# A change to a kernel

A Trainium2 kernel in Tile. Each change is traced through the code before it is run; then its result is given, and at the end why.

## The inputs

From the reference program:

~~~python
kernel_name = 'mk_sandwich_d1_jaxref_r8_0d89ff'
~~~

The reference program's inputs, by name, type and shape:

~~~text
L0_attn_x: float32 [16, 256, 128]
L0_attn_w_qkv: float32 [128, 384]
L0_attn_w_out: float32 [128, 128]
L0_attn_b_out: float32 [128]
L0_ffn_ln1_w: float32 [2, 128]
L0_ffn_ln1_b: float32 [2, 128]
L0_ffn_ln2_w: float32 [2, 128]
L0_ffn_ln2_b: float32 [2, 128]
L0_ffn_wq: float32 [2, 128, 128]
L0_ffn_wk: float32 [2, 128, 128]
L0_ffn_wv: float32 [2, 128, 128]
L0_ffn_wo: float32 [2, 128, 128]
L0_ffn_bq: float32 [2, 128]
L0_ffn_bk: float32 [2, 128]
L0_ffn_bv: float32 [2, 128]
L0_ffn_bo: float32 [2, 128]
L0_ffn_gate_w: float32 [2, 128, 8]
L0_ffn_gate_b: float32 [2, 8]
L0_ffn_e_w1: float32 [2, 8, 128, 512]
L0_ffn_e_b1: float32 [2, 8, 512]
L0_ffn_e_w2: float32 [2, 8, 512, 128]
L0_ffn_e_b2: float32 [2, 8, 128]
~~~

## The kernel

This version passes the check below. Parts that the changes do not touch are left out, as marked.

~~~python
import math
from contextlib import ExitStack
import concourse.bass as bass
import concourse.tile as tile
from concourse import mybir
from concourse.masks import make_identity
from concourse._compat import with_exitstack
F32 = mybir.dt.float32
F32R = mybir.dt.float32r
BF16 = mybir.dt.bfloat16
I32 = mybir.dt.int32
AF = mybir.ActivationFunctionType
ALU = mybir.AluOpType
AX = mybir.AxisListType
PSUM = bass.MemoryType.PSUM
B, T, D = 16, 256, 128
H, HD = 16, 8
L, E, DFF = 2, 8, 512
P = 128
NF = DFF // P
EPS = 1e-5
SCALE = 1.0 / math.sqrt(HD)
NEG = -(2.0 ** 100)
# ... lines 24 to 39 stand in the diff
    tc: tile.TileContext,
    x: bass.AP,
    vecs: bass.AP,
    rows: bass.AP,
# ... lines 44 to 55 stand in the diff
    nc = tc.nc
    const = ctx.enter_context(tc.tile_pool(name="const", bufs=1))
    work = ctx.enter_context(tc.tile_pool(name="work", bufs=2))
    small = ctx.enter_context(tc.tile_pool(name="small", bufs=4))
    ps_s = ctx.enter_context(tc.tile_pool(name="ps_s", bufs=1, space=PSUM))
    ps_a = ctx.enter_context(tc.tile_pool(name="ps_a", bufs=1, space=PSUM))
    ps_m = ctx.enter_context(tc.tile_pool(name="ps_m", bufs=2, space=PSUM))
    dram = ctx.enter_context(tc.tile_pool(name="dram", bufs=1, space=bass.MemoryType.DRAM))
    z = [const.tile([P, 2, D], F32, name=f"z_{b}") for b in range(B)]
    hT2 = [const.tile([P, 2 * T], F32, name=f"hT2_{g}") for g in range(B // 2)]
# ... lines 66 to 77 stand in the diff
    row = const.tile([P, NROW], F32, name="row")
    nc.scalar.dma_start(wqk_sb[:, 0], wqk[0])
    nc.scalar.dma_start(vec, vecs)
    nc.scalar.dma_start(wvo_sb[:, 0], wvo[0])
    nc.sync.dma_start(row, rows.partition_broadcast(P))
    for a in range(1, 3):
        nc.scalar.dma_start(wqk_sb[:, a], wqk[a])
# ... lines 85 to 92 stand in the diff
    nc.vector.memset(pick, 0.0)
    for a in range(2):
        h = slice(64 * a, 64 * a + 64)
        for u in range(2):
# ... lines 97 to 105 stand in the diff
            out=mask_q[:, c], in_=mask_q[:, c], compare_op=ALU.is_ge, fill=NEG, base=0,
            pattern=[[-1, P]], channel_multiplier=1,
        )
    mask_h = const.tile([P, 4, 64], BF16, name="mask_h")
    for a in range(2):
        h = slice(64 * a, 64 * a + 64)
        nc.gpsimd.tensor_copy(mask_h[h], mask_q[h, :, h])
    NQ = 4
    qk_rows = [const.tile([P, NJ, 2, T], F32R, name=f"qk_rows_{i}") for i in range(NQ)]
    minus = work.tile([2, NJ * T], F32, tag="hl", name="minus", bufs=1)
    nc.vector.memset(minus, -1.0)
    cuts_sb = work.tile([2, 2, T], F32, tag="pT", name="cuts_sb", bufs=4)
    nc.sync.dma_start(cuts_sb, cuts)
    for i in range(NQ):
        nc.vector.memset(qk_rows[i][:, 0:4].bitcast(F32), 0.0)
        nc.gpsimd.memset(qk_rows[i][:, 4:8].bitcast(F32), 0.0)
        for r in range(2):
            o = 64 * r + ROWMAX
            nc.sync.dma_start(
                qk_rows[i][o : o + 2, :, 1].bitcast(F32), minus.rearrange("p (j t) -> p j t", j=NJ)
            )
            o = 64 * r + ROWCUT
            nc.sync.dma_start(
                qk_rows[i][o : o + 9 : 8].rearrange("p j w t -> p j (w t)").bitcast(F32),
                cuts_sb.rearrange("p w t -> p (w t)").unsqueeze(1).to_broadcast([2, NJ, 2 * T]),
            )
    NV = 2
    va = [const.tile([P, 4, H, 32], F32, name=f"va_{i}") for i in range(NV)]
    for v in va:
        nc.gpsimd.memset(v, 0.0)
        for r in range(2):
            nc.gpsimd.memset(v[:, :, 8 * r : 8 * r + 8, 16 * r + 1 : 16 * r + 2], 1.0)
    def stats(mv, src, tag):
        for i in range(mv.shape[1]):
            st = small.tile([P, 6], F32, tag="st", name=f"st_{tag}_{i}")
            nc.vector.bn_stats(st, src[:, i])
            nc.vector.bn_aggr(mv[:, i], st)
    def rsqrt_of(mv, tag):
        n = mv.shape[1]
        rs = small.tile([P, n], F32, tag=f"rs{n}", name=f"rs_{tag}")
        nc.gpsimd.tensor_scalar(rs, mv[:, :, 1], EPS, None, ALU.add)
        nc.gpsimd.tensor_tensor(rs, rs, nhalf[:, 0:n], ALU.pow)
        return rs
    def shift_of(mv, rs, tag):
        n = mv.shape[1]
        sh = small.tile([P, n], F32, tag=f"sh{n}", name=f"sh_{tag}")
        nc.vector.scalar_tensor_tensor(sh, mv[:, :, 0], -1.0, rs, ALU.mult, ALU.mult)
        return sh
    def scaled(dst, src, rs, sh):
        for i in range(src.shape[1]):
            nc.scalar.activation(
                dst[:, i], src[:, i], AF.Identity, bias=sh[:, i : i + 1], scale=rs[:, i : i + 1]
            )
    def normalized(dst, src, tag):
        mv = moments(src.shape[1], tag)
        stats(mv, src, tag)
        rs = rsqrt_of(mv, tag)
        for i in range(src.shape[1]):
            nc.vector.tensor_scalar(
                dst[:, i], src[:, i], mv[:, i, 0:1], rs[:, i : i + 1], ALU.subtract, ALU.mult
            )
    def moments(n, tag):
        return small.tile([P, n, 2], F32, tag=f"mv{n}", name=f"mv_{tag}")
    def transposed(srcs, tag):
        pt = ps_m.tile([P, 4, P], F32, tag="m", name=f"pt_{tag}")
        for i, src in enumerate(srcs):
            nc.tensor.transpose(pt[:, i], src, ident)
        return pt[:, 0 : len(srcs)].rearrange("p i t -> p (i t)")
    TILES = [(None, 0), (0, 0), (0, 2), (None, 4), (0, 4), (0, 6)]
    def scores_max(n, i, mx, tag):
        u, j0 = TILES[n]
        nj = 4 if u is None else 2
        q, k = qk_rows[i % NQ][:, :, 0], qk_rows[i % NQ][:, :, 1]
        sc = ps_s.tile([P, NA, 512], F32, tag="s1", name=f"s1_{tag}")
        s = sc.rearrange("p a (j k) -> p a j k", j=nj)
        for c in range(2):
            for a in range(NA):
                h = slice(64 * a, 64 * a + 64)
                o = 64 * c if u is None else P + 64 * c
                nc.tensor.matmul(
                    s[:, a, :, o : o + 64], pick[h, c], mask_h[h, 0:nj],
                    start=(c == 0), stop=False, skip_group_check=True,
                )
        for j in range(nj):
            for a in range(NA):
                rows_a = slice(64 * a, 64 * a + ROWMAX)
                qs = q[rows_a, j0 + j, 0:P] if u is None else q[rows_a, j0 + j, P:]
                ks = k[rows_a, j0 + j, 0:P] if u is None else k[rows_a, j0 + j]
                nc.tensor.matmul(
                    s[:, a, j], qs, ks, start=False, stop=(j == nj - 1), skip_group_check=True
                )
        nc.vector.tensor_reduce(
            mx[:, 0 if u is None else 1, :, j0 : j0 + nj], s, AX.X, ALU.max
        )
    def scores_exp(n, i, tag):
# ... lines 201 to 203 left out
        sc = ps_s.tile([P, NA, 512], F32, tag="s2", name=f"s2_{tag}")
        s = sc.rearrange("p a (j q) -> p a j q", j=nj)
        for j in range(nj):
            for a in range(NA):
                rows_a = slice(64 * a, 64 * a + ROWMAX + 2)
                ks = k[rows_a, j0 + j, P:] if u is None else k[rows_a, j0 + j, 0:P]
                qs = q[rows_a, j0 + j, P:] if u is None else q[rows_a, j0 + j]
                nc.tensor.matmul(
                    s[:, a, j], ks, qs, start=(j == 0), stop=(j == nj - 1), skip_group_check=True
                )
        pT = work.tile([P, NA, 512], F32, tag="pT", name=f"pT_{tag}", bufs=4)
        nc.scalar.activation(pT, sc, AF.Exp, scale=SCALE)
        p = pT.rearrange("p a (j q) -> p a j q", j=nj)
        for a in range(NA):
            diag = p[:, a, :, 0:P]
            nc.gpsimd.affine_select(
                out=diag, in_=diag, compare_op=ALU.is_ge, fill=0.0, base=0,
                pattern=[[0, nj], [1, P]], channel_multiplier=-1,
            )
        return p
    def weighted(n, b, p, av, first):
# ... lines 225 to 228 left out
        for j in range(nj):
            for a in range(NA):
# ... lines 231 to 233 left out
                nc.tensor.matmul(
                    o[:, P:] if u is None else o, v[:, i, 8 * par + 4 * a + jj % 4], p[:, a, j],
                    start=(c not in first), stop=False, skip_group_check=True,
                )
                first.add(c)
    NT = len(TILES)
    EARLY, MAIN, LATE = 0, 1, 2
    class Plan:
        def __init__(self):
            self.steps = []
        def put(self, slot, fn, phase=LATE):
            self.steps.append((slot, phase, len(self.steps), fn))
        def emit(self):
            with tc.manual_schedule():
                for _, _, _, fn in sorted(self.steps, key=lambda s: s[:3]):
                    fn()
    def plan_norm(plan, slots, src, dst, tag):
        st = {}
        def first():
            st["mv"] = moments(2, tag)
            stats(st["mv"], src(), tag)
        def second():
            st["rs"] = rsqrt_of(st["mv"], tag)
        def third():
            sh = shift_of(st["mv"], st["rs"], tag)
            scaled(dst(), src(), st["rs"], sh)
        plan.put(slots[0], first)
        plan.put(slots[1], second, EARLY)
        plan.put(slots[2], third)
    def plan_pair(plan, i, a, sources, applied, hT_of, done=None):
        s0, g = NT * i, i // 2
        st = {}
        def normed(k):
            if k == 0:
                st["xn"] = work.tile([P, 4, D], F32, tag="xn", name=f"xn_{i}", bufs=1)
            return st["xn"][:, 2 * k : 2 * k + 2]
        def transpose():
            st["pt"] = transposed([st["xn"][:, k] for k in range(4)], f"i{i}")
        def to_hT():
            st["hT"] = work.tile([P, 2 * T], F32, tag="hT", name=f"hT_{i}")
            hT_of(st["hT"], st["pt"])
        def project(w):
            if w == 1:
                st["hl"] = work.tile([P, 4, 2, T], F32, tag="hl", name=f"hl_{i}", bufs=1)
            st["pp"] = ps_m.tile([P, 2, T], F32, tag="p", name=f"pp_{i}_{w}", bufs=1)
            nc.tensor.matmul(st["pp"], wqk_sb[:, a, w], st["hT"], start=True, stop=True)
        def bias(w):
            c = (C_BQ, C_BK)[w] + a
            return vec[:, c : c + 1]
        def high(w):
            nc.scalar.activation(
                st["hl"][:, 2 * w].bitcast(F32R), st["pp"], AF.Identity, bias=bias(w)
            )
        def low(w):
            nc.vector.scalar_tensor_tensor(
                st["hl"][:, 2 * w + 1], st["pp"], bias(w), st["hl"][:, 2 * w],
                ALU.add, ALU.subtract,
            )
        def place(k):
            for n in range(4):
                q, kk = n // 2, 2 + n % 2
                nc.sync.dma_start(
                    qk_rows[(i + k) % NQ][n : P : 8].bitcast(F32),
                    st["hl"][:, q : kk + 1 : kk - q, k],
                )
        def values():
            st["pv"] = ps_m.tile([P, 4, D], F32, tag="m", name=f"pv_{i}")
            for k in range(4):
                nc.tensor.matmul(
                    st["pv"][:, k], st["hT"][:, k * P : (k + 1) * P], wvo_sb[:, a, 0],
# ... lines 304 to 312 left out
        for k in range(2):
            slot = s0 - 34 + 6 * k
            plan_norm(
                plan, (slot, slot + 1, slot + 1), lambda k=k: sources(k), lambda k=k: normed(k),
                f"i{i}_{k}",
            )
            if applied:
                plan.put(s0 - 19 + 6 * k, lambda k=k: applied(k))
        plan.put(s0 - 24, transpose)
        plan.put(s0 - 24, to_hT)
        plan.put(s0 - 22, lambda: project(1))
        plan.put(s0 - 20, lambda: high(1))
        plan.put(s0 - 19, lambda: low(1))
        plan.put(s0 - 18, lambda: project(0))
        plan.put(s0 - 18, lambda: high(0))
        plan.put(s0 - 15, lambda: low(0))
        plan.put(s0 - 15, lambda: place(0))
        plan.put(s0 - 11, lambda: place(1))
        plan.put(s0 - 2, values)
        plan.put(s0 - 1, to_va)
    def plan_sequence(plan, i, a, b, tag, after):
        s0 = NT * i
        st = {}
        first = set()
        def maximum(n):
            if n == 0:
                st["mx"] = small.tile([P, 2, NA, NJ], F32, tag="mx", name=f"mx_{tag}")
            scores_max(n, i, st["mx"], f"{tag}_{n}")
        def transpose_max():
            st["pm"] = ps_m.tile([P, 512], F32, tag="m", name=f"pm_{tag}")
            for u in range(2):
                nc.tensor.transpose(
                    st["pm"][0:H, u * P : (u + 1) * P],
                    st["mx"][:, u].rearrange("p a j -> p (a j)"), ident,
                )
        def high_max():
            st["hi"] = work.tile([H, T], F32R, tag="mhi", name=f"mhi_{tag}")
            nc.scalar.activation(st["hi"], st["pm"][0:H, 0:T], AF.Identity)
        def low_max():
            lo = work.tile([H, T], F32, tag="mlo", name=f"mlo_{tag}")
            hi = st["hi"].bitcast(F32)
            nc.vector.tensor_tensor(lo, st["pm"][0:H, 0:T], hi, ALU.subtract)
            for n, src in enumerate((hi, lo)):
                nc.sync.dma_start(
                    qk_rows[i % NQ][ROWMAX + n : P : 64, :, 0].bitcast(F32), src
                )
        def exps(n):
            if n == 0:
                st["av"] = ps_a.tile([P, 2, T], F32, tag="a", name=f"av_{tag}")
            st["p", n] = scores_exp(n, i, f"{tag}_{n}")
        def evict():
            st["at"] = work.tile([P, 2, T], F32, tag="at", name=f"at_{tag}")
            nc.scalar.copy(st["at"], st["av"])
        def compact():
            st["y"] = work.tile([P, T], F32, tag="y", name=f"y_{tag}")
            st["sums"] = work.tile([P, 32], F32, tag="sums", name=f"sums_{tag}")
            nc.sync.dma_start(st["sums"], st["at"][1:P:16])
            nc.sync.dma_start(st["y"], st["at"][0:P:2])
        def inverse():
            inv = dram.tile([8, 2 * T], F32, tag="inv", name=f"inv_{tag}", bufs=2)
            nc.vector.reciprocal(st["sums"], st["sums"])
            nc.sync.dma_start(inv.rearrange("r (c k) -> (r c) k", k=32), st["sums"])
            st["inv"] = inv
        def spread():
            st["r"] = work.tile([P, T], F32, tag="r", name=f"r_{tag}")
            for t in range(2):
                nc.sync.dma_start(
                    st["r"][t:P:2],
                    st["inv"][:, t * T : (t + 1) * T].unsqueeze(1).to_broadcast([8, HD, T]),
                )
        def divide():
            nc.gpsimd.tensor_tensor(st["y"], st["y"], st["r"], ALU.mult)
        def project_out():
            po = ps_m.tile([P, 512], F32, tag="m", name=f"po_{tag}")
            for k in range(2):
                nc.tensor.matmul(
                    po[:, k * D : (k + 1) * D], st["y"][:, k * P : (k + 1) * P], wvo_sb[:, a, 1],
                    start=True, stop=True,
                )
            st["po"] = po[:, 0 : 2 * D].rearrange("p (k d) -> p k d", k=2)
        def products(n):
            for k in (n, n + 1):
                weighted(k, b, st["p", k], st["av"], first)
        for n in range(NT):
            plan.put(s0 - 10 + n, lambda n=n: maximum(n), MAIN)
            plan.put(s0 + n, lambda n=n: exps(n), MAIN)
        for n in range(0, NT, 2):
            plan.put(s0 + n + 3, lambda n=n: products(n))
        plan.put(s0 - 4, transpose_max)
        plan.put(s0 - 4, high_max)
        plan.put(s0 - 3, low_max)
        plan.put(s0 + 8, evict)
        plan.put(s0 + 8, compact)
        plan.put(s0 + 10, inverse)
        plan.put(s0 + 12, spread)
# ... lines 408 to 463 stand in the diff
            def bias():
                st["x"] = load_x(b, "xr", 2)
                st["ao"] = work.tile([P, 2, D], F32, tag="ao", name=f"ao_{b}")
                bo = row[:, R_BOUT : R_BOUT + D].unsqueeze(1).to_broadcast([P, 2, D])
                nc.vector.tensor_tensor(st["ao"], po(), bo, ALU.add)
            def an():
                st["an"] = work.tile([P, 2, D], F32, tag="an", name=f"an_{b}")
                return st["an"]
            def residual():
                nc.gpsimd.tensor_tensor(st["an"], st["x"], st["an"], ALU.add)
                nc.sync.dma_start(x1_dram[b], st["an"])
            plan.put(s, bias)
            plan_norm(plan, (s + 1, s + 3, s + 3), lambda: st["ao"], an, f"a{b}")
            plan.put(s + 7, residual)
            plan_norm(plan, (s + 9, s + 12, s + 12), lambda: st["an"], lambda: z[b], f"z{b}")
        for g in range(B // 2):
            def source(k, g=g):
                return x0[2 * g + k]
            plan_pair(plan, 2 * g, 0, source, None, lambda dst, pt: nc.scalar.copy(dst, pt))
# ... lines 483 to 489 stand in the diff
        bv = work.tile([P, P], F32, tag="bv", name=f"bv_{l}")
        nc.vector.tensor_scalar(bv, ones, vec[:, C_BV + l : C_BV + l + 1], None, ALU.mult)
        pb = ps_m.tile([P, 512], F32, tag="m", name=f"pbv_{l}")
        nc.tensor.matmul(pb[:, 0:D], bv, wvo_sb[:, 1 + l, 1], start=True, stop=True)
        bo = const.tile([P, D], F32, name=f"bo_{l}")
        o = R_BO + l * D
        nc.vector.tensor_tensor(bo, pb[:, 0:D], row[:, o : o + D], ALU.add)
        def to_hT(dst, pt):
            nc.scalar.activation(
                dst, pt, AF.Identity,
                bias=vec[:, C_LN1B + l : C_LN1B + l + 1], scale=vec[:, C_LN1W + l : C_LN1W + l + 1],
            )
        def after(plan, s, b, po):
            st = {}
            g, k = divmod(b, 2)
            h = hT2[g][:, k * T : (k + 1) * T]
# ... lines 506 to 512 stand in the diff
            def affine():
                nc.scalar.activation(
                    h, st["pt"], AF.Identity,
                    bias=vec[:, C_LN2B + l : C_LN2B + l + 1],
                    scale=vec[:, C_LN2W + l : C_LN2W + l + 1], accum_out=hs[:, b : b + 1],
                )
            plan.put(s, residual)
            plan_norm(plan, (s + 1, s + 3, s + 3), lambda: z[b], zn, f"c{l}_{b}")
            plan.put(s + 4, transpose)
            plan.put(s + 5, affine)
            finish(plan, s + 8, b, h)
        for g in range(B // 2):
            def source(k, g=g):
                return z[2 * g + k]
# ... lines 527 to 535 stand in the diff
            st["pg"] = ps_m.tile([P, 512], F32, tag="m", name=f"pg0_{b}")
            for k in range(2):
                nc.tensor.matmul(
                    st["pg"][:, k * E : (k + 1) * E], h[:, k * P : (k + 1) * P], gw_sb[:, 0],
                    start=True, stop=True,
                )
        def logits():
            gb = row[:, R_GB : R_GB + E].unsqueeze(1).to_broadcast([P, 2, E])
            nc.vector.tensor_tensor(
                lg_tok[:, 2 * b : 2 * b + 2],
                st["pg"][:, 0 : 2 * E].rearrange("p (k e) -> p k e", k=2), gb, ALU.add,
# ... lines 547 to 597 stand in the diff
            st["hb"] = work.tile([P, P], F32, tag="hb", name=f"hb_{b}")
            nc.gpsimd.tensor_scalar(st["hb"], ones, hs[:, b : b + 1], 1.0 / T, ALU.mult, ALU.mult)
        def gate():
            st["pg"] = ps_m.tile([P, 512], F32, tag="m", name=f"pg1_{b}")
            nc.tensor.matmul(st["pg"][:, 0:E], st["hb"], gw_sb[:, 1], start=True, stop=True)
        def logits():
            nc.vector.tensor_tensor(
                lg_seq[:, b], st["pg"][:, 0:E], row[:, R_GB + E : R_GB + 2 * E], ALU.add
            )
        plan.put(s - 2, spread)
        plan.put(s, gate)
        plan.put(s + 1, logits)
# ... lines 610 to 650 stand in the diff
def kernel(**inputs):
    import numpy as np
    import concourse.bacc as bacc
    from concourse.bass_utils import run_bass_kernel_spmd
    a = {k.removeprefix("L0_"): np.asarray(v) for k, v in inputs.items()}
    def ffn(name):
        return a[f"ffn_{name}"]
    w_qkv = a["attn_w_qkv"]
    wq = np.stack([w_qkv[:, 0:D], *ffn("wq")])
    wk = np.stack([w_qkv[:, D : 2 * D], *ffn("wk")])
    wv = np.stack([w_qkv[:, 2 * D :], *ffn("wv")])
    wo = np.stack([a["attn_w_out"], *ffn("wo")])
    qk_order = np.arange(D).reshape(NA, NJ, HD).transpose(0, 2, 1).ravel()
    v_order = np.arange(D).reshape(NA, 2, 4, HD).transpose(1, 0, 2, 3).ravel()
    o_order = np.arange(D).reshape(NA, 2, 2, 2, HD).transpose(0, 3, 1, 4, 2).ravel()
    zero = np.zeros((1, D), np.float32)
    bq = np.concatenate([zero, ffn("bq")])[:, qk_order]
    bk = np.concatenate([zero, ffn("bk")])[:, qk_order]
# ... lines 669 to 682 stand in the diff
        "x": a["attn_x"],
        "vecs": vecs,
        "rows": rows,
# ... lines 686 to 697 stand in the diff
    ins, args = {}, []
    for name, v in arrays.items():
        v = np.ascontiguousarray(v)
        ins[f"in_{name}"] = v
        args.append(
            nc.dram_tensor(f"in_{name}", v.shape, mybir.dt.from_np(v.dtype), kind="ExternalInput").ap()
        )
    args.append(nc.dram_tensor("out_0", (B, T, D), F32, kind="ExternalOutput").ap())
    with tile.TileContext(nc) as tc:
        sandwich_kernel(tc, *args)
    res = run_bass_kernel_spmd(nc, [ins], core_ids=[0])
    return res.results[0]["out_0"]
~~~

## The check

Each version is built for the chip and then run in the instruction-level simulator with its race detector on. The run must end, and the outputs must be finite and agree with the reference within bounds. A version can fail by a data race, a semaphore race, a deadlock, NaN or inf, wrong values, a read of memory that it has not written, or a refusal by the build. The simulator fills memory that was never written with NaN and refuses most reads of bytes that still belong to an earlier tile. Tile gives a tile its slot at its first write; tiles of one tag take their slots in the order in which the code first writes them, while other ready work may be reordered; a deadlock over slots is found when the kernel is built.

## Change 1, to the kernel above

~~~diff
--- before.py
+++ after.py
@@ -24,16 +24,25 @@
 BIG = 3.0e38
 NA, NJ = 2, 8
 ROWMAX, ROWCUT = 60, 4
+TR = 256
+NB = B * T // TR
+NTILE = 2 * B * T // TR + E - 1
 C_LN1W, C_LN1B, C_LN2W, C_LN2B = 0, L, 2 * L, 3 * L
 C_BQ = 4 * L
 C_BK = C_BQ + 1 + L
 C_BV = C_BK + 1 + L
-C_B1 = C_BV + L
-NVEC = C_B1 + E * NF
+NVEC = C_BV + L
 R_BOUT, R_BO = 0, D
 R_GB = R_BO + L * D
 R_IOTA = R_GB + L * E
-NROW = R_IOTA + E
+R_BASE = R_IOTA + E
+R_STEP = R_BASE + E
+R_LESS = R_STEP + NB
+R_TILE = R_LESS + E * E
+NROW = R_TILE + NTILE
+W_2, W_B1 = DFF, 2 * DFF
+W_B2 = W_B1 + NF
+NW = W_B2 + D
 @with_exitstack
 def sandwich_kernel(
     ctx: ExitStack,
@@ -44,12 +53,8 @@
     wqk: bass.AP,
     wvo: bass.AP,
     gw: bass.AP,
-    b2: bass.AP,
-    w1_tok: bass.AP,
-    w2_tok: bass.AP,
-    w1_seq: bass.AP,
-    w2_seq: bass.AP,
-    b1_seq: bass.AP,
+    w_tok: bass.AP,
+    w_seq: bass.AP,
     cuts: bass.AP,
     out: bass.AP,
 ):
@@ -66,12 +71,17 @@
     lg_tok = const.tile([P, 2 * B, E], F32, name="lg_tok")
     lg_seq = const.tile([P, B, E], F32, name="lg_seq")
     hs = const.tile([P, B], F32, name="hs")
+    oh_tok = const.tile([P, 2, 2 * B, E], F32, name="oh_tok")
+    w_tok2 = const.tile([P, 2 * B, 2], F32, name="w_tok2")
+    at_tok = const.tile([P, 2 * B, 2], F32, name="at_tok")
+    x_rows = dram.tile([E * NB * TR, D], F32, name="x_rows")
+    y_rows = dram.tile([NTILE * TR, D], F32, name="y_rows")
     x1_dram = [dram.tile([P, 2, D], F32, name=f"x1_{b}") for b in range(B)]
     def load_x(b, tag, bufs):
         t = work.tile([P, 2, D], F32, tag=tag, name=f"{tag}_{b}", bufs=bufs)
         nc.sync.dma_start(t, x[b].rearrange("(i p) d -> p i d", p=P))
         return t
-    x0 = {b: load_x(b, "x0", 5) for b in range(4)}
+    x0 = {b: load_x(b, "x0", 6) for b in range(4)}
     wqk_sb = const.tile([P, 3, 2, P], F32, name="wqk_sb")
     wvo_sb = const.tile([P, 3, 2, D], F32, name="wvo_sb")
     vec = const.tile([P, NVEC], F32, name="vec")
@@ -85,8 +95,6 @@
         nc.scalar.dma_start(wvo_sb[:, a], wvo[a])
     gw_sb = const.tile([P, L, E], F32, name="gw_sb")
     nc.scalar.dma_start(gw_sb, gw)
-    b2_sb = const.tile([E, L, D], F32, name="b2_sb")
-    nc.scalar.dma_start(b2_sb, b2)
     ident = const.tile([P, P], F32, name="ident")
     make_identity(nc, ident)
     pick = const.tile([P, 2, P], BF16, name="pick")
@@ -97,9 +105,16 @@
             nc.vector.tensor_copy(pick[h, u, 64 * u : 64 * u + 64], ident[h, h])
     ones = const.tile([P, P], F32, name="ones")
     nc.gpsimd.memset(ones, 1.0)
+    before = const.tile([P, P], F32, name="before")
+    nc.gpsimd.affine_select(
+        out=before, in_=ones, compare_op=ALU.is_gt, fill=0.0, base=0, pattern=[[1, P]],
+        channel_multiplier=-1,
+    )
+    zeros = work.tile([P, 8 * D], F32, tag="w", name="zeros", bufs=3)
+    nc.gpsimd.memset(zeros, 0.0)
     nhalf = const.tile([P, 4], F32, name="nhalf")
     nc.gpsimd.memset(nhalf, -0.5)
-    mask_q = const.tile([P, 4, P], BF16, name="mask_q")
+    mask_q = work.tile([P, 4, P], BF16, tag="an", name="mask_q")
     nc.gpsimd.memset(mask_q, 0.0)
     for c in range(4):
         nc.gpsimd.affine_select(
@@ -408,56 +423,41 @@
         plan.put(s0 + 14, divide)
         plan.put(s0 + 16, project_out)
         after(plan, s0 + 16, b, lambda: st["po"])
-    def top2(lg, n, tag):
+    def top2(lg, oh, w, pos, tag):
+        n = lg.shape[1]
         io = row[:, R_IOTA : R_IOTA + E].unsqueeze(1).to_broadcast([P, n, E])
-        def stile(w, name):
-            return small.tile([P, n, w], F32, tag=f"{name}_{n}", name=f"{name}_{tag}", bufs=1)
-        rows_of = work.tile([P, 4, n, E], F32, tag="hl", name=f"top_{tag}", bufs=1)
-        tmp, rest = rows_of[:, 2], rows_of[:, 3]
-        oh, mxs, pos = [], [], stile(2, "pos")
-        src = lg
-        for k in range(2):
-            mk = stile(1, f"mk{k}")
+        st = {}
+        def stile(k, name, width=1):
+            st[name, k] = small.tile(
+                [P, n, width], F32, tag=f"{name}{k}_{n}", name=f"{name}{k}_{tag}", bufs=1
+            )
+            return st[name, k]
+        def largest(k):
+            src = st["rest", 0] if k else lg
+            mk, tmp = stile(k, "mk"), stile(k, "tmp", E)
             nc.vector.tensor_reduce(mk, src, AX.X, ALU.max)
             nc.vector.tensor_tensor(tmp, src, mk.to_broadcast([P, n, E]), ALU.is_equal)
             nc.vector.tensor_tensor(tmp, tmp, io, ALU.mult)
-            nc.vector.tensor_reduce(pos[:, :, k : k + 1], tmp, AX.X, ALU.min)
-            o = rows_of[:, k]
+        def place(k):
+            nc.vector.tensor_reduce(pos[:, :, k : k + 1], st["tmp", k], AX.X, ALU.min)
             nc.vector.tensor_tensor(
-                o, io, pos[:, :, k : k + 1].to_broadcast([P, n, E]), ALU.is_equal
-            )
-            oh.append(o)
-            mxs.append(mk)
+                oh[k], io, pos[:, :, k : k + 1].to_broadcast([P, n, E]), ALU.is_equal
+            )
             if k == 0:
-                src = rest
-                nc.vector.scalar_tensor_tensor(src, o, -BIG, lg, ALU.mult, ALU.add)
-        w = stile(2, "w2")
-        ex = stile(1, "ex")
-        nc.vector.tensor_tensor(ex, mxs[1], mxs[0], ALU.subtract)
-        nc.scalar.activation(ex, ex, AF.Exp)
-        nc.vector.tensor_scalar(w[:, :, 0:1], ex, 1.0, None, ALU.add)
-        nc.vector.reciprocal(w[:, :, 0:1], w[:, :, 0:1])
-        nc.vector.tensor_tensor(w[:, :, 1:2], ex, w[:, :, 0:1], ALU.mult)
-        for k in range(2):
-            nc.vector.tensor_tensor(
-                oh[k], oh[k], w[:, :, k : k + 1].to_broadcast([P, n, E]), ALU.mult
-            )
-        return oh, w, pos
-    def add_b2(l, b, cws, tag):
-        pc = ps_m.tile([P, 512], F32, tag="m", name=f"pc_{tag}")
-        cT = small.tile([E, 2 * P], F32, tag="cT", name=f"cT_{tag}", bufs=2)
-        for i in range(2):
-            nc.tensor.transpose(pc[0:E, i * P : (i + 1) * P], cws[i], ident)
-        nc.vector.tensor_copy(cT, pc[0:E, 0 : 2 * P])
-        pb = ps_m.tile([P, 512], F32, tag="m", name=f"pb_{tag}")
-        for i in range(2):
-            nc.tensor.matmul(
-                pb[:, i * D : (i + 1) * D], cT[:, i * P : (i + 1) * P], b2_sb[:, l],
-                start=True, stop=True,
-            )
-        nc.vector.tensor_tensor(
-            z[b], z[b], pb[:, 0 : 2 * D].rearrange("p (i d) -> p i d", i=2), ALU.add
-        )
+                rest = stile(0, "rest", E)
+                nc.vector.scalar_tensor_tensor(rest, oh[0], -BIG, lg, ALU.mult, ALU.add)
+        def exp():
+            ex = stile(0, "ex")
+            nc.vector.tensor_tensor(ex, st["mk", 1], st["mk", 0], ALU.subtract)
+            nc.scalar.activation(ex, ex, AF.Exp)
+        def weigh():
+            ex = st["ex", 0]
+            nc.vector.tensor_scalar(w[:, :, 0:1], ex, 1.0, None, ALU.add)
+            nc.vector.reciprocal(w[:, :, 0:1], w[:, :, 0:1])
+            nc.vector.tensor_tensor(w[:, :, 1:2], ex, w[:, :, 0:1], ALU.mult)
+        return [
+            lambda: largest(0), lambda: place(0), lambda: largest(1), exp, lambda: place(1), weigh
+        ]
     def attention_0(plan):
         def after(plan, s, b, po):
             st = {}
@@ -483,7 +483,7 @@
             for b in (2 * g, 2 * g + 1):
                 if b + 4 < B:
                     def load(b=b):
-                        x0[b + 4] = load_x(b + 4, "x0", 5)
+                        x0[b + 4] = load_x(b + 4, "x0", 6)
                     plan.put(NT * 2 * g - 26 + 2 * (b % 2), load)
                 plan_sequence(plan, b, 0, b, f"0_{b}", after)
     def layer_attention(plan, l, i0, finish):
@@ -506,7 +506,8 @@
             def residual():
                 nc.vector.tensor_tensor(z[b], z[b], po(), ALU.add)
             def zn():
-                st["zn"] = work.tile([P, 2, D], F32, tag="an", name=f"zn{l}_{b}")
+                st["zn"] = work.tile([P, 2, D], F32, tag="x0", name=f"zn{l}_{b}", bufs=6)
+                zns[b] = st["zn"]
                 return st["zn"]
             def transpose():
                 st["pt"] = transposed([st["zn"][:, k] for k in range(2)], f"c{l}_{b}")
@@ -527,9 +528,32 @@
             def biased(k, g=g):
                 zk = z[2 * g + k]
                 nc.gpsimd.tensor_tensor(zk, zk, bo.unsqueeze(1).to_broadcast([P, 2, D]), ALU.add)
+            if l == 1:
+                for k in range(2):
+                    plan_combine(plan, NT * 2 * g - 40 + 6 * k, 2 * g + k)
             plan_pair(plan, i0 + 2 * g, 1 + l, source, biased, to_hT)
             for b in (2 * g, 2 * g + 1):
                 plan_sequence(plan, i0 + b, 1 + l, b, f"{1 + l}_{b}", after)
+    def plan_combine(plan, s, b):
+        st = {}
+        def gather():
+            st["y"] = work.tile([P, 4, D], F32, tag="w", name=f"yg_{b}", bufs=3)
+            for i in range(4):
+                nc.gpsimd.indirect_dma_start(
+                    st["y"][:, i], None, y_rows,
+                    bass.IndirectOffsetOnAxis(
+                        ap=ix_y[:, 2 * b + i // 2, i % 2 : i % 2 + 1], axis=0
+                    ),
+                )
+        def add():
+            for i in range(4):
+                zt = z[b][:, i // 2]
+                nc.vector.scalar_tensor_tensor(
+                    zt, st["y"][:, i], w_tok2[:, 2 * b + i // 2, i % 2 : i % 2 + 1], zt,
+                    ALU.mult, ALU.add,
+                )
+        plan.put(s, gather)
+        plan.put(s + 4, add)
     def finish_tok(plan, s, b, h):
         st = {}
         def gate():
@@ -547,51 +571,171 @@
             )
         plan.put(s, gate)
         plan.put(s + 1, logits)
+        if b % 2:
+            plan_rows(plan, s + 6, b // 2)
+    taken = [row[:, R_BASE : R_BASE + E]]
+    zns = {}
+    def plan_rows(plan, s, g):
+        n = slice(4 * g, 4 * g + 4)
+        oh = [oh_tok[:, k, n] for k in range(2)]
+        st = {}
+        def pos():
+            st["pos"] = small.tile([P, 4, 2], F32, tag="pos4", name=f"pos_{g}")
+            return st["pos"]
+        steps = top2(lg_tok[:, n], oh, w_tok2[:, n], pos(), f"t{g}")
+        def both():
+            st["m"] = small.tile([P, 4, E], F32, tag="both", name=f"both_{g}", bufs=2)
+            nc.vector.tensor_tensor(st["m"], oh[0], oh[1], ALU.add)
+        def rank():
+            pr = ps_m.tile([P, 512], F32, tag="m", name=f"pr_{g}")
+            st["pr"] = pr[:, 0 : 5 * E].rearrange("p (i e) -> p i e", e=E)
+            nc.tensor.matmul(
+                st["pr"][:, 0:4], before, st["m"], start=True, stop=False, skip_group_check=True
+            )
+            for i in range(4):
+                nc.tensor.matmul(
+                    st["pr"][:, i + 1 :], ones,
+                    st["m"][:, i : i + 1].to_broadcast([P, 4 - i, E]),
+                    start=False, stop=(i == 3), skip_group_check=True,
+                )
+        def address():
+            rk = small.tile([P, 4, E], F32, tag="rk", name=f"rk_{g}", bufs=1)
+            base = taken[0]
+            nc.vector.tensor_tensor(
+                rk, st["pr"][:, 0:4], base.unsqueeze(1).to_broadcast([P, 4, E]), ALU.add
+            )
+            taken[0] = small.tile([P, E], F32, tag="taken", name=f"taken_{g}", bufs=2)
+            nc.vector.tensor_tensor(taken[0], st["pr"][:, 4], base, ALU.add)
+            tmp = small.tile([P, 4, E], F32, tag="rk_oh", name=f"rk_oh_{g}", bufs=1)
+            for k in range(2):
+                nc.vector.tensor_tensor(tmp, rk, oh[k], ALU.mult)
+                nc.vector.tensor_reduce(at_tok[:, n, k : k + 1], tmp, AX.X, ALU.add)
+            st["ix"] = small.tile([P, 4, 2], I32, tag="ix", name=f"ix_{g}", bufs=2)
+            nc.vector.tensor_copy(st["ix"], at_tok[:, n])
+        def scatter(i):
+            for k in range(2):
+                put = nc.gpsimd.indirect_dma_start(
+                    x_rows,
+                    bass.IndirectOffsetOnAxis(ap=st["ix"][:, i, k : k + 1], axis=0),
+                    zns[2 * g + i // 2][:, i % 2], None,
+                ).ins
+                tc.declare_no_dep(put, group="rows", reason="distinct rows")
+                tc.add_to_no_dep_group("rows", put)
+                puts.append(put)
+                nc.gpsimd.memset(apart, 0.0)
+        for i, fn in enumerate(steps):
+            plan.put(s + i // 3, fn)
+        plan.put(s + 1, both)
+        plan.put(s + 2, rank)
+        plan.put(s + 6, address)
+        for i in range(4):
+            plan.put(s + 7 + i, lambda i=i: scatter(i))
+    puts = []
+    apart = const.tile([1, 1], F32, name="apart")
     plan = Plan()
     attention_0(plan)
+    fill = x_rows.rearrange("(c p r) d -> c p (r d)", p=P, r=8)
+    for c in range(fill.shape[0]):
+        plan.put(3 * c, lambda c=c: nc.sync.dma_start(fill[c], zeros))
     layer_attention(plan, 0, B, finish_tok)
     plan.emit()
-    oh, _, _ = top2(lg_tok, 2 * B, "t")
-    cw_tok = oh[0]
-    nc.vector.tensor_tensor(cw_tok, oh[0], oh[1], ALU.add)
-    for b in range(B):
-        add_b2(0, b, [cw_tok[:, 2 * b + k] for k in range(2)], f"t{b}")
-    def second_matmul(gT, w2, ntile, tag, n):
-        pool, kind = ((ps_a, "a"), (ps_m, "m"))[n % 2]
-        po = pool.tile([P, 4, D], F32, tag=kind, name=f"pe_{tag}")
-        for i in range(ntile):
+    def expert(w, e, tag):
+        t = work.tile([P, NW], F32, tag="w", name=f"w_{tag}", bufs=3)
+        nc.sync.dma_start(t, w[bass.ds(e, 1)].squeeze(0))
+        return (
+            t[:, 0:W_2], t[:, W_2:W_B1].rearrange("p (f d) -> p f d", f=NF), t[:, W_B1:W_B2],
+            t[:, W_B2:NW],
+        )
+    def run_expert(w, h, n, tag):
+        w1, w2, b1, _ = w
+        gs = work.tile([P, NF, T], F32, tag="pT", name=f"gs_{tag}", bufs=4)
+        for f2 in range(NF // 2):
+            ph = ps_s.tile([P, 2, 512], F32, tag=f"s{1 + f2}", name=f"ph_{tag}_{f2}")
+            for q in range(2):
+                f = 2 * f2 + q
+                nc.tensor.matmul(
+                    ph[:, q, 0:T], w1[:, f * P : (f + 1) * P], h, start=True, stop=True
+                )
+                nc.scalar.activation(gs[:, f], ph[:, q, 0:T], AF.Gelu, bias=b1[:, f : f + 1])
+        pool, kind, bufs = ((ps_a, "a", 1), (ps_m, "p", 1))[n % 2]
+        po = pool.tile([P, 4, D], F32, tag=kind, name=f"pe_{tag}", bufs=bufs)
+        for i in range(2):
             for f in range(NF):
                 nc.tensor.matmul(
-                    po[:, i], gT[f // 2][:, f % 2, i * P : (i + 1) * P], w2[:, f],
+                    po[:, i], gs[:, f, i * P : (i + 1) * P], w2[:, f],
                     start=(f == 0), stop=(f == NF - 1),
                 )
-        return po
-    def expert(tag):
-        w = work.tile([P, 2, DFF], F32, tag="w", name=f"w_{tag}", bufs=3)
-        return w[:, 0], w[:, 1].rearrange("p (f d) -> p f d", f=NF)
-    for e in range(E):
-        w1, w2 = expert(f"t{e}")
-        nc.sync.dma_start(w1, w1_tok[e])
-        nc.sync.dma_start(w2, w2_tok[e])
-        for g in range(B // 2):
-            tag = f"{g}_{e}"
-            gT = []
-            for f2 in range(NF // 2):
-                ph = ps_s.tile([P, 2, 512], F32, tag=f"s{1 + f2}", name=f"ph_{tag}_{f2}")
-                gT.append(work.tile([P, 2, 2 * T], F32, tag="pT", name=f"gT_{tag}_{f2}", bufs=4))
-                for k in range(2):
-                    f = 2 * f2 + k
-                    nc.tensor.matmul(
-                        ph[:, k], w1[:, f * P : (f + 1) * P], hT2[g], start=True, stop=True
-                    )
-                    c = C_B1 + e * NF + f
-                    nc.scalar.activation(gT[f2][:, k], ph[:, k], AF.Gelu, bias=vec[:, c : c + 1])
-            po = second_matmul(gT, w2, 4, tag, g)
-            for i in range(4):
-                zt = z[2 * g + i // 2][:, i % 2]
-                nc.vector.scalar_tensor_tensor(
-                    zt, po[:, i], cw_tok[:, 4 * g + i, e : e + 1], zt, ALU.mult, ALU.add
-                )
+        return po[:, 0:2]
+    def small_op(shape, name, fn):
+        t = small.tile(shape, F32, tag=name, name=name, bufs=1)
+        fn(t)
+        return t
+    base = row[:, R_BASE : R_BASE + E]
+    count = small_op([P, E], "count", lambda t: nc.vector.tensor_tensor(
+        t, taken[0], base, ALU.subtract))
+    over = small_op([P, E, NB], "over", lambda t: nc.vector.tensor_tensor(
+        t, count.unsqueeze(2).to_broadcast([P, E, NB]),
+        row[:, R_STEP : R_STEP + NB].unsqueeze(1).to_broadcast([P, E, NB]), ALU.is_gt))
+    tiles = small_op([P, E], "tiles", lambda t: nc.vector.tensor_reduce(t, over, AX.X, ALU.add))
+    less = small_op([P, E, E], "less", lambda t: nc.vector.tensor_tensor(
+        t, tiles.unsqueeze(1).to_broadcast([P, E, E]),
+        row[:, R_LESS : R_LESS + E * E].rearrange("p (e f) -> p e f", f=E), ALU.mult))
+    first = small_op([P, E], "first", lambda t: nc.vector.tensor_reduce(t, less, AX.X, ALU.add))
+    end = small_op([P, E], "end", lambda t: nc.vector.tensor_tensor(t, first, tiles, ALU.add))
+    way = small_op([P, E], "way", lambda t: nc.vector.scalar_tensor_tensor(
+        t, first, float(TR), base, ALU.mult, ALU.subtract))
+    number = row[0:1, R_TILE : R_TILE + NTILE]
+    table = [1, NTILE, E]
+    past = small_op(table, "past", lambda t: nc.vector.tensor_tensor(
+        t, end[0:1].unsqueeze(1).to_broadcast(table), number.unsqueeze(2).to_broadcast(table),
+        ALU.is_le))
+    mine = small_op([1, NTILE, 1], "mine", lambda t: nc.vector.tensor_reduce(t, past, AX.X, ALU.add))
+    nc.vector.tensor_scalar(mine, mine, float(E - 1), None, ALU.min)
+    shown = small_op([1, NTILE, 1], "shown", lambda t: nc.vector.tensor_scalar(
+        t, mine, -float(E), None, ALU.add))
+    nc.vector.tensor_tensor(
+        past, row[0:1, R_IOTA : R_IOTA + E].unsqueeze(1).to_broadcast(table),
+        shown.to_broadcast(table), ALU.is_equal)
+    nc.vector.tensor_tensor(past, past, way[0:1].unsqueeze(1).to_broadcast(table), ALU.mult)
+    block = small_op([1, NTILE, 1], "block", lambda t: nc.vector.tensor_reduce(
+        t, past, AX.X, ALU.add))
+    nc.vector.scalar_tensor_tensor(
+        block[:, :, 0], block[:, :, 0], -1.0 / TR, number, ALU.mult, ALU.add)
+    nc.vector.tensor_scalar(block, block, float(E * NB - 1), None, ALU.min)
+    ix_tile = const.tile([1, NTILE, 2], I32, name="ix_tile")
+    nc.vector.tensor_copy(ix_tile[:, :, 0:1], mine)
+    nc.vector.tensor_copy(ix_tile[:, :, 1:2], block)
+    ix_y = const.tile([P, 2 * B, 2], I32, name="ix_y")
+    for k in range(2):
+        step = work.tile([P, 2 * B, E], F32, tag="hl", name=f"step_{k}", bufs=1)
+        nc.vector.tensor_tensor(
+            step, oh_tok[:, k], way.unsqueeze(1).to_broadcast([P, 2 * B, E]), ALU.mult)
+        to = small_op([P, 2 * B, 1], "to", lambda t: nc.vector.tensor_reduce(
+            t, step, AX.X, ALU.add))
+        nc.vector.tensor_tensor(ix_y[:, :, k : k + 1], at_tok[:, :, k : k + 1], to, ALU.add)
+    x_blocks = x_rows.rearrange("(c i p) d -> c p i d", i=2, p=P)
+    y_blocks = y_rows.rearrange("(c i p) d -> c p i d", i=2, p=P)
+    for m in range(NTILE):
+        e = nc.sync.value_load(ix_tile[0:1, m, 0:1], min_val=0, max_val=E - 1)
+        c = nc.sync.value_load(ix_tile[0:1, m, 1:2], min_val=0, max_val=E * NB - 1)
+        w = expert(w_tok, e, f"t{m}")
+        xt = work.tile([P, 2, D], F32, tag="x0", name=f"xt_{m}", bufs=6)
+        load = nc.sync.dma_start(xt, x_blocks[bass.ds(c, 1)].squeeze(0)).ins
+        if m == 0:
+            for put in puts:
+                tc.add_manual_dep(
+                    load, put.name,
+                    mybir.DependencyInfo(mybir.DependencyClass.Sync, mybir.DependencyReason.DATA),
+                )
+        h = work.tile([P, T], F32, tag="hT", name=f"ht_{m}")
+        nc.scalar.activation(
+            h, transposed([xt[:, i] for i in range(2)], f"t{m}"), AF.Identity,
+            bias=vec[:, C_LN2B : C_LN2B + 1], scale=vec[:, C_LN2W : C_LN2W + 1],
+        )
+        po = run_expert(w, h, m, f"t{m}")
+        y = work.tile([P, 2, D], F32, tag="ao", name=f"y_{m}")
+        nc.vector.tensor_tensor(y, po, w[3].unsqueeze(1).to_broadcast([P, 2, D]), ALU.add)
+        nc.gpsimd.dma_start(y_blocks[m], y)
     def finish_seq(plan, s, b, h):
         st = {}
         def spread():
@@ -610,41 +754,29 @@
     plan = Plan()
     layer_attention(plan, 1, 0, finish_seq)
     plan.emit()
-    oh, we, pos = top2(lg_seq, B, "s")
+    oh_seq = work.tile([P, 2, B, E], F32, tag="hl", name="oh_seq", bufs=1)
+    we = const.tile([P, B, 2], F32, name="we")
+    pos = const.tile([P, B, 2], F32, name="pos")
+    for fn in top2(lg_seq, [oh_seq[:, k] for k in range(2)], we, pos, "s"):
+        fn()
     ix = const.tile([1, B, 2], I32, name="ix")
     nc.vector.tensor_scalar(ix, pos[0:1], float(E), None, ALU.add)
-    cw_seq = oh[0]
-    nc.vector.tensor_tensor(cw_seq, oh[0], oh[1], ALU.add)
-    for b in range(B):
-        add_b2(1, b, [cw_seq[:, b]] * 2, f"s{b}")
     for b in range(B):
         g, i = divmod(b, 2)
         h = hT2[g][:, i * T : (i + 1) * T]
         for k in range(2):
             tag = f"s{b}_{k}"
             e = nc.sync.value_load(ix[0:1, b, k : k + 1], min_val=0, max_val=E - 1)
-            w1, w2 = expert(tag)
-            b1 = work.tile([P, NF], F32, tag="b1", name=f"b1_{tag}", bufs=4)
-            nc.sync.dma_start(b1, b1_seq[bass.ds(e, 1)].squeeze(0))
-            nc.sync.dma_start(w1, w1_seq[bass.ds(e, 1)].squeeze(0))
-            nc.sync.dma_start(w2, w2_seq[bass.ds(e, 1)].squeeze(0))
-            gs = work.tile([P, NF, T], F32, tag="pT", name=f"gs_{tag}", bufs=4)
-            gT = [gs[:, 0:2], gs[:, 2:4]]
-            for f2 in range(NF // 2):
-                ph = ps_s.tile([P, 2, 512], F32, tag=f"s{1 + f2}", name=f"ph_{tag}_{f2}")
-                for q in range(2):
-                    f = 2 * f2 + q
-                    nc.tensor.matmul(
-                        ph[:, q, 0:T], w1[:, f * P : (f + 1) * P], h, start=True, stop=True
-                    )
-                    nc.scalar.activation(gs[:, f], ph[:, q, 0:T], AF.Gelu, bias=b1[:, f : f + 1])
-            po = second_matmul(gT, w2, 2, tag, k)
+            w = expert(w_seq, e, tag)
+            po = run_expert(w, h, k, tag)
+            y = work.tile([P, 2, D], F32, tag="ao", name=f"y_{tag}")
+            nc.vector.tensor_tensor(y, po, w[3].unsqueeze(1).to_broadcast([P, 2, D]), ALU.add)
             nc.vector.scalar_tensor_tensor(
-                z[b], po[:, 0:2], we[:, b, k : k + 1], z[b], ALU.mult, ALU.add
+                z[b], y, we[:, b, k : k + 1], z[b], ALU.mult, ALU.add
             )
         x1 = work.tile([P, 2, D], F32, tag="xr", name=f"x1_{b}", bufs=2)
         nc.sync.dma_start(x1, x1_dram[b])
-        o = work.tile([P, 2, D], F32, tag="o", name=f"o_{b}")
+        o = work.tile([P, 2, D], F32, tag="an", name=f"o_{b}")
         normalized(o, z[b], f"o{b}")
         nc.gpsimd.tensor_tensor(o, o, x1, ALU.add)
         nc.sync.dma_start(out[b].rearrange("(i p) d -> p i d", p=P), o)
@@ -669,14 +801,16 @@
     bv = ffn("bv")[:, o_order]
     b1 = ffn("e_b1").reshape(L, E, NF, P)
     vecs = np.concatenate(
-        [ffn("ln1_w").T, ffn("ln1_b").T, ffn("ln2_w").T, ffn("ln2_b").T, bq.T, bk.T, bv.T,
-         b1[0].reshape(E * NF, P).T], 1,
+        [ffn("ln1_w").T, ffn("ln1_b").T, ffn("ln2_w").T, ffn("ln2_b").T, bq.T, bk.T, bv.T], 1,
     )
     rows = np.concatenate(
         [a["attn_b_out"], ffn("bo").ravel(), ffn("gate_b").ravel(),
-         np.arange(E, dtype=np.float32) - E]
-    )
-    w2 = ffn("e_w2").reshape(L, E, NF, P, D).transpose(0, 1, 3, 2, 4)
+         np.arange(E) - E, np.arange(E) * (NB * TR), np.arange(NB) * TR,
+         (np.arange(E)[None] < np.arange(E)[:, None]).ravel(), np.arange(NTILE)]
+    ).astype(np.float32)
+    w2 = ffn("e_w2").reshape(L, E, NF, P, D).transpose(0, 1, 3, 2, 4).reshape(L, E, P, NF * D)
+    b2 = np.broadcast_to(ffn("e_b2")[:, :, None], (L, E, P, D))
+    experts = np.concatenate([ffn("e_w1"), w2, b1.transpose(0, 1, 3, 2), b2], 3)
     half = np.arange(T).reshape(1, T) // 64 - 2 * np.arange(2).reshape(2, 1)
     cuts = np.stack([half == 0, np.where(half == 1, NEG, 0.0)], 1).astype(np.float32)
     arrays = {
@@ -686,12 +820,8 @@
         "wqk": np.stack([wq[:, :, qk_order], wk[:, :, qk_order]], 2),
         "wvo": np.stack([wv[:, :, v_order], wo[:, o_order]], 2),
         "gw": ffn("gate_w").transpose(1, 0, 2),
-        "b2": ffn("e_b2").transpose(1, 0, 2),
-        "w1_tok": ffn("e_w1")[0],
-        "w2_tok": w2[0],
-        "w1_seq": ffn("e_w1")[1],
-        "w2_seq": w2[1],
-        "b1_seq": b1[1].transpose(0, 2, 1),
+        "w_tok": experts[0],
+        "w_seq": experts[1],
         "cuts": cuts,
     }
     nc = bacc.Bacc("TRN2", target_bir_lowering=False, num_devices=1)
~~~

### Trace

1. The diff, in order.
   - Constants: TR=256, NB=16, NTILE=39, NROW=535, NVEC=16, NW=1156.
   - Arguments: `w_tok` and `w_seq` replace six weight inputs.
   - New const tiles `oh_tok`, `w_tok2`, `at_tok`, `before`. New DRAM tiles `x_rows` [32768,128] and `y_rows` [9984,128].
   - Tag `x0` goes from 5 to 6 buffers. `b2_sb` goes. `mask_q` moves to tag `an`, and `zeros` uses tag `w`.
   - `top2` becomes a list of steps, and `add_b2` goes.
   - `zn` moves to tag `x0`. `plan_combine` gathers under tag `w`.
   - `finish_tok` calls `plan_rows`, which adds a PSUM tile `pr` on tag `m`, index tiles and scatters.
   - 32 fills, routing arithmetic, a 39-tile expert loop and new host arrays follow.

2. Host arrays. `experts` joins 512+512+4+128 = 1156 columns, which equals NW; offsets 512, 1024 and 1028 match `expert`. The rows vector is 408+8+16+64+39 = 535 = NROW. The shapes agree.

3. Is the SBUF still large enough?
   - Const: `qk_rows` 65536, `z` 16384, `hT2` 16384, `va` 16384, the rest about 17184; 131872 bytes.
   - Work: pT 16384, w 3×4640, hl 8192, x0 6144 and the others; about 71520.
   - Small: about 6784, with `past` (1248) and the three 512-byte `tmp`/`rest` rows of the 16-wide call among the largest.
   - The sum is about 210176 against about 208 KiB. The visible tiles fit by about 2.8 KB.

4. Routing values. `before` keeps 1 where column > partition, so the first matmul gives strict ranks. It has `start=True` and writes slots 0 to 3 of `pr`. The `ones` matmuls use `start=False` on slots i+1 to 4. Does slot 4 start clean? The Trainium skill's PSUM page says that the first flag clears bits over the whole bank, so slot 4 is overwritten at i=0 and added to afterwards.

5. Tile table. `over` counts n·256 < count, a ceiling; at most 32+7 = 39 tiles. `block` = m − first + 16e, clipped at 127. An unused tile takes expert 7 and rows past its count, which the fills set to zero. Every gathered row lies in a written block of `y_rows`. Values hold.

6. Do scatter and load race? Fills stand at slots 0 to 93; the first scatter stands at slot 139. The first put meets the fills through tracked writes, and later puts follow it on the gpsimd queue. Puts are exempt from each other but go to distinct rows. Issue order would not finish them before a read, but `if m == 0:` adds a Sync dependency on every put. `xt_1` shares tag `x0` with `xt_0`, so its load follows on the same sync queue. This closes, given that the printed API calls accept these arguments.

7. Tag `x0` for `zn`. With A = 6i+16, an even-b tile is written at A+3 and last scattered at A+28; a new tile comes every 6 slots. At most 5 are live against 6 buffers.

8. PSUM banks: s1 takes 2, s2 takes 2, `a` 1, `m` 2, `p` 1; eight in all. Tag `m` has two slots and no more. `pr` is a new tile there, and it lives long: `plan.put(s + 2, rank)` writes it and `plan.put(s + 6, address)` reads it last. Who else holds `m` in those slots?

9. Slots for sequence i, s0 = 6i.
   - `after` is called with s = 6i+16. `finish(plan, s + 8, b, h)` gives 6i+24, `plan_rows(plan, s + 6, b // 2)` gives 6i+30. So `rank` is at 6i+32 and `address` at 6i+36.
   - `plan.put(s + 4, transpose)` in the layer is at 6i+20, with its reader `affine` at 6i+21.
   - `plan.put(s0 - 4, transpose_max)` and `high_max` are at 6i−4, with `low_max` at 6i−3.
   - Modulo 6 these writes fall on 2, 2 and 2.

10. First trip: g=0, b=1, i=17. `rank` is at 134 and `address` at 138. The layer transpose at 134 belongs to i=19 (114+20), `affine` at 135. `transpose_max` at 134 belongs to i=23 (138−4), `high_max` 134, `low_max` 135. All three sequences exist, since layer 0 covers i = 16 to 31. All have phase LATE, so the put order decides: i=17, i=19, i=23.

11. Slot 134 therefore writes `pr_0`, then `pt` of i=19, then `pm` of i=23, all on tag `m`.
    - `pr_0` takes one slot, and `pt` the other. Earlier holders (a `pg` of slots 132 and 133, a `pt` of slot 132) are done.
    - `pm` needs a slot. `pr_0` is freed only after `address` (VectorE, 138), and `pt` only after `affine` (ScalarE, 135).
    - On ScalarE, `high_max` (134) precedes `affine` and reads `pm`. On VectorE, `low_max` (135) precedes `address` and reads `pm`.
    - So `pm` waits for `affine`, `affine` stands behind `high_max`, and `high_max` waits for `pm`. A cycle.

12. Could reordering break it? If `affine` passed `high_max`, `pt` would be released. But the steps are emitted inside `with tc.manual_schedule():`, sorted by slot, which reads as keeping the written order. The old layout fits that reading: `pm` and the layer's `pt` share slots 2 and 3 modulo 6, `pg` spans 0 to 1, the `pt` of `plan_pair` is used within slot 0 modulo 12, `po` is used within slot 4, and `pv` spans 10 to 11 modulo 12. At most two were live at once. The new `pr` makes three.

13. Does it recur or get excused? Middle trip g=2, i=21: `rank` at 158, the transpose of i=23 at 158, `transpose_max` of i=27 at 158. Same triple. For g=7, i=31, no later layer-0 sequence exists, so only `pr` remains. The failing trip is already the first.

14. Remaining places. `plan_combine` adds at s0−36 and s0−30, before the statistics at s0−34 and s0−28. Tag `w` holds two gathers at most. `run_expert` uses `a` and `p`, one bank each. `mask_q` is 1024 bytes in an `an` slot. No other fault appears.

15. Weighing. Arithmetic, space and DRAM ordering hold on the printed lines. The one certain excess is three live `m` tiles in two slots at schedule slot 134, with the releases behind readers of the third tile. Given the fixed order, the build should find a deadlock over slots. The residual doubt is whether manual scheduling lets `affine` pass `high_max`.

Verdict before the run: it deadlocks (chance of passing: 24 in 100).

### Result

The version deadlocked.

~~~text
DeadlockException: Deadlock detected!
Tile x1_2_15304 (needed by I-15305, InstDMACopy from kernel.py::778) is waiting for a slot of tag 'xr' of pool 'work' (bufs=2); all of that tag's slots are held by x1_0_15134, x1_1_15219.
Tile pm_1_7_6133 (needed by I-6134, InstMatmult from kernel.py::359) is waiting for a slot of tag 'm' of pool 'ps_m' (bufs=2); all of that tag's slots are held by pr_0_6117, pt_c0_3_6123.
If the tiles on a line above must be live at the same time, raise bufs= for their tag or give some of them another tag.
  line 836, in kernel: with tile.TileContext(nc) as tc:
~~~

## Trying a fix

Step 11 found this: pr_0 and pt_c0_3 hold both slots of tag m while pm_1_7 (i=23) waits. The xr line, with x1_2 behind x1_0 and x1_1, likely only follows from that block. The repair must keep pr out of the pm/pt slots.

~~~diff
--- before.py
+++ after.py
@@ -627,5 +627,5 @@
             plan.put(s + i // 3, fn)
         plan.put(s + 1, both)
-        plan.put(s + 2, rank)
+        plan.put(s + 5, rank)
         plan.put(s + 6, address)
         for i in range(4):
~~~

In plan_rows s is 0 modulo 12, so pr now lives over slots 5 and 6. The po of slot 4 is read in its own slot, and slot 6 adds only one pg: two live tiles at most. The pm and pt of slots 8 and 9 come after address. No space is added, and both has two buffers against a period of 12. What remains is a fault hidden behind the deadlock, in the scatters, the routed loads or the values. Chance of passing: 85 in 100.

The patched version passed the check.

The run confirms that moving `rank` alone clears the slot deadlock and that no second fault showed; the patched version was not run on a chip. It cures the fault and adds no dependency, but leaves one schedule slot instead of four between `rank` and `address`. "The repair must keep pr out of the pm/pt slots" is too strong: `address` put straight after `rank` at s+2 would by the code free `pr` before `pm`.

## Why change 1 failed

A tile that finds its tag full waits for the last use of a holder. When the last reader of every holder stands, in its own engine's order, behind a reader of the waiting tile, nothing can move. The two slots come from `bufs=2` on `ps_m`, and the order from `tc.manual_schedule()`, which the message fits. Before the change this plan had no `pr`, so the code kept at most two tiles of the tag live.

On a chip. The build stops while the instructions are being ordered, so no program exists and nothing reaches a chip.

The trace in hindsight. Steps 9 to 11 decided it, and they hold.

Step 12 rested on a reading of `tc.manual_schedule()`, that the written order is kept; the result fits it. That the tiles fit (step 3) and the scatter-to-load ordering of step 6 are borne out by the build and the simulator run of the patched version, which changes only one schedule slot. Step 5 is too general on unused tiles: if expert 7 fills all 16 of its blocks, the clip at 127 makes an unused tile read a block of real rows. This does no harm, because no index in `ix_y` points to the output of an unused tile.

To carry over. When a step that holds a PSUM tile is added to a hand-ordered plan, list for each slot, modulo the period, every tile of its tag from first write to last use, and compare the count with `bufs`. Then see whether the readers that would free a slot stand behind readers of the waiting tile.
